# A change to a kernel

A Trainium2 kernel in raw Bass. Each change is traced through the code before it is run; then its result is given, and at the end why.

## The inputs

From the reference program:

~~~python
kernel_name = 'mk_perceiver_d4_seqx_r4_8d9d63'
~~~

The reference program's inputs, by name, type and shape:

~~~text
x: float32 [16, 64, 256]
ctx_1024: float32 [16, 1601, 256]
mask_Bx1x1xS2_fk0: float32 [16, 1, 1, 1601]
mask_BxS2_ik0: int32 [16, 1601]
L0_xattn_Wq: float32 [256, 256]
L0_xattn_bq: float32 [256]
L0_xattn_Wk: float32 [256, 256]
L0_xattn_bk: float32 [256]
L0_xattn_Wv: float32 [256, 256]
L0_xattn_bv: float32 [256]
L0_xattn_Wo: float32 [256, 256]
L0_xattn_bo: float32 [256]
L0_attn_qkv_w: float32 [768, 256]
L0_attn_proj_w: float32 [256, 256]
L0_attn_proj_b: float32 [256]
L0_attn_slopes: float32 [16]
L0_ffn_gate_w: float32 [64, 256]
L0_ffn_gate_bias: float32 [64]
L0_ffn_Wg: float32 [64, 176, 256]
L0_ffn_Wu: float32 [64, 176, 256]
L0_ffn_Wd: float32 [64, 256, 176]
L0_ffn_Sg: float32 [352, 256]
L0_ffn_Su: float32 [352, 256]
L0_ffn_Sd: float32 [256, 352]
L1_xattn_Wq: float32 [256, 256]
L1_xattn_bq: float32 [256]
L1_xattn_Wk: float32 [256, 256]
L1_xattn_bk: float32 [256]
L1_xattn_Wv: float32 [256, 256]
L1_xattn_bv: float32 [256]
L1_xattn_Wo: float32 [256, 256]
L1_xattn_bo: float32 [256]
L1_attn_Wq: float32 [256, 1024]
L1_attn_Wk: float32 [256, 1024]
L1_attn_Wv: float32 [256, 1024]
L1_attn_Wo: float32 [1024, 256]
L1_ffn_fast_b: float32 [16, 16]
L1_ffn_w_fc: float32 [1024, 256]
L1_ffn_w_proj: float32 [256, 1024]
L1_ffn_u: float32 [1024, 16]
L1_ffn_v: float32 [16, 256]
L1_ffn_gate: float32 []
L2_xattn_Wq: float32 [256, 256]
L2_xattn_bq: float32 [256]
L2_xattn_Wk: float32 [256, 256]
L2_xattn_bk: float32 [256]
L2_xattn_Wv: float32 [256, 256]
L2_xattn_bv: float32 [256]
L2_xattn_Wh: float32 [256, 256]
L2_xattn_bh: float32 [256]
L2_attn_lower_bound: float32 [256]
L2_attn_W_in: float32 [256, 768]
L2_attn_b_in: float32 [768]
L2_attn_W_out: float32 [256, 256]
L2_attn_b_out: float32 [256]
L2_attn_gamma: float32 [256]
L2_attn_beta: float32 [256]
L2_ffn_router_w: float32 [256, 14]
L2_ffn_w1: float32 [14, 256, 512]
L2_ffn_b1: float32 [14, 512]
L2_ffn_w2: float32 [14, 512, 256]
L2_ffn_b2: float32 [14, 256]
L3_xattn_Wq: float32 [256, 256]
L3_xattn_bq: float32 [256]
L3_xattn_Wk: float32 [256, 256]
L3_xattn_bk: float32 [256]
L3_xattn_Wv: float32 [256, 256]
L3_xattn_bv: float32 [256]
L3_xattn_Wo: float32 [256, 256]
L3_xattn_bo: float32 [256]
L3_attn_Wq: float32 [256, 256]
L3_attn_bq: float32 [256]
L3_attn_Wk: float32 [256, 256]
L3_attn_bk: float32 [256]
L3_attn_Wv: float32 [256, 256]
L3_attn_bv: float32 [256]
L3_ffn_W1: float32 [1024, 256]
L3_ffn_b1: float32 [1024]
L3_ffn_W2: float32 [256, 1024]
L3_ffn_b2: float32 [256]
L3_ffn_scale: float32 []
~~~

## The kernel

This version passes the check below. Parts that the changes do not touch are left out, as marked.

~~~python
from collections import namedtuple
from contextlib import ExitStack, contextmanager
import numpy as np
import concourse.bass as bass
from concourse import mybir
F32 = mybir.dt.float32
I32 = mybir.dt.int32
F32R = mybir.dt.float32r
ALU = mybir.AluOpType
ACT = mybir.ActivationFunctionType
AX = mybir.AxisListType
P = 128
B, S, D = 16, 64, 256
TOK = B * S
TILES = TOK // P
# ... lines 16 to 25 left out
def stage(nc, names):
    sems = [nc.alloc_semaphore(f"{n}_{nc.next_id()}") for n in names.split()]
# ... lines 28 to 32 left out
def spread(ap, shape):
    return ap.to_broadcast(list(shape))
class Net:
    def __init__(self, nc, dram, ctx):
        self.nc, self.dram = nc, dram
        self.ctx = ctx
        self.x = self.sb("x_tok", [P, TILES, D])
        self.xnT = self.sb("xnT", [P, KC, TOK])
        self.actT = self.sb("actT", [P, KC, TOK])
# ... lines 42 to 48 left out
        self.qT = self.sb("qT", [P, KC, TOK])
# ... lines 50 to 53 left out
        whole = [ctx.enter_context(nc.psum_tensor(f"banks{i}", [P, 2048], F32)) for i in range(2)]
# ... lines 55 to 57 left out
    def eight_chunks(self, name):
        narrow = self.actT
        with self.nc.sbuf_tensor(name, [P, 8, TOK], F32) as self.actT:
            yield
        self.actT = narrow
    def sb(self, name, shape, dt=F32, ctx=None):
        return (ctx or self.ctx).enter_context(self.nc.sbuf_tensor(name, shape, dt))
# ... lines 65 to 142 left out
def refresh(net, tag, add=None, query=None, xn=None):
    nc, d = net.nc, net.dram
    names = ("made biased added stats_ready var_ready std_ready rstd_ready xn_ready turned taken wq_in mask_in q_full "
             "bias_scaled q_ready m_full m_high m_low stored")
    with ExitStack() as mem, stage(nc, names) as (
            block, made, biased, added, stats_ready, var_ready, std_ready, rstd_ready, xn_ready, turned, taken, wq_in,
            mask_in, q_full, bias_scaled, q_ready, m_full, m_high, m_low, stored):
# ... lines 150 to 170 left out
        if query:
            @block.sync
            def _(sp):
# ... lines 174 to 178 left out
                if mask:
                    sp.wait_ge(m_high, 1)
                    sp.wait_ge(m_low, 1)
                    sp.dma_start(query.m_rows, m_parts[:].bitcast(F32)).then_inc(stored, 16)
                    sp.wait_ge(stored, 16)
# ... lines 184 to 222 left out
        def _(dve):
            for t in range(TILES + 1):
# ... lines 225 to 243 left out
                if mask and t == MASK_AT:
# ... lines 245 to 247 left out
                    else:
                        nc.vector.tensor_scalar(m[:], m[:].bitcast(I32), 0.0, -3e38, ALU.is_equal, ALU.mult).then_inc(m_full, 1)
# ... lines 250 to 284 left out
def cross_attention(net, tag, wk, bk, wv, bv, qT, m_rows, ahead):
# ... lines 286 to 299 left out
    with ExitStack() as mem, stage(nc, names) as (
# ... lines 301 to 364 left out
        def _(sp):
            def load_context(b, k):
                sp.dma_start(staged(b, k), d["ctxT"][bass.ds(b, 1), k].rearrange("o p n -> p (o n)")).then_inc(raw_in[k], 16)
            def load_masks(b, u):
                rows = m_rows[bass.ds(b, 1)].rearrange("o r n -> r (o n)")
# ... lines 370 to 408 left out
        def _(pe):
# ... lines 410 to 426 left out
            def scores(b, u, c, g):
# ... lines 428 to 432 left out
                shift = nm[:, c].unsqueeze(1)
# ... lines 434 to 551 left out
        def _(dve):
# ... lines 553 to 579 left out
            def take_v(b, u, n, bank):
                lo, hi = VALUE_TILES[n]
                dve.wait_ge(v_full, VALUES * b + n + 1)
                for t in range(lo, hi):
                    w = P if t < KEY_TILES - 1 else LAST_KEYS
                    heads = v[0:w, u, t].rearrange("p (h x f) -> p h x f", x=3, f=16)[:, :, 0:3:2]
                    ins = nc.vector.tensor_tensor(
                        heads, bank[0:w, (t - lo) * D:(t - lo + 1) * D].rearrange("p (h e f) -> p h e f", e=2, f=16),
                        bvb[0:w].rearrange("p (h e f) -> p h e f", e=2, f=16), ALU.add)
                ins.then_inc(v_taken, 1)
            def divide(b, bank):
# ... lines 591 to 594 left out
                nc.vector.tensor_tensor(net.actT[:, 0:KC, bass.ds(b * S, S)], num[:], rec[:], ALU.mult).then_inc(out_ready, 1)
            def take_q(b, u):
                for e in range(2):
                    nc.vector.tensor_scalar(qb[:, u, :, e * S:(e + 1) * S], qT[:, :, bass.ds(b * S, S)],
# ... lines 599 to 673 left out
def self_attention(net, tag, width, chunks, wts, extra_bias, ahead):
    with ExitStack() as mem:
        F = chunks * P
        qT = net.sb(tag + "_qT", [P, chunks, TOK], ctx=mem)
        kT = net.sb(tag + "_kT", [P, chunks, TOK], ctx=mem)
# ... lines 679 to 725 left out
def rotary_moved(net, tag, chunks, wts, outs):
# ... lines 727 to 732 left out
    with ExitStack() as mem, stage(nc, names) as (
# ... lines 734 to 736 left out
        raw = net.sb(tag + "_raw", [P, RING, TOK], ctx=mem)
        swap = net.sb(tag + "_swap", [P, RING, TOK], ctx=mem)
        part = net.sb(tag + "_part", [P, RING, 2, TOK], ctx=mem)
        def by_batch(a):
            return a.rearrange("p (b s) -> p b s", s=S)
        def table(r):
# ... lines 743 to 778 left out
        def _(dve):
            dve.wait_ge(tab_in, 16)
            for n in range(len(UNITS) + 1):
                if n < len(UNITS):
# ... lines 783 to 785 left out
                    nc.vector.tensor_tensor(by_batch(part[:, n % RING, 0]), by_batch(raw[:, n % RING]), table(0),
                                            ALU.mult).then_inc(multiplied, 1)
                if n:
                    m = n - 1
                    dve.wait_ge(swapped[m % RING], 16 * BLOCKS * (m // RING + 1))
                    nc.vector.tensor_tensor(by_batch(part[:, m % RING, 1]), by_batch(swap[:, m % RING]), table(1),
# ... lines 792 to 798 left out
def attend_pairs(net, tag, width, chunks, wv, extra_bias, qT, kT, ahead):
# ... lines 800 to 805 left out
    with ExitStack() as mem, stage(nc, names) as (
# ... lines 807 to 819 left out
        if extra_bias == "alibi":
            slopes = net.sb(tag + "_slopes", [P, HEADS], ctx=mem)
            bias = net.sb(tag + "_bias", [P, HEADS, S], ctx=mem)
            qm = net.sb(tag + "_qm", [P, 2, chunks, TOK], ctx=mem)
# ... lines 824 to 826 left out
        def place(h):
# ... lines 828 to 830 left out
        def per_head(a):
            return spread(a.unsqueeze(2), (P, HEADS, S))
# ... lines 833 to 841 left out
        def _(pe):
            def scores(n):
# ... lines 844 to 847 left out
                for h in range(HEADS):
                    j, at = place(h)
# ... lines 850 to 910 left out
        def _(dve):
            def shift_scores(n):
# ... lines 913 to 920 left out
                else:
                    nc.vector.scalar_tensor_tensor(sc[:, u], net.ps[0].rearrange("p (h s) -> p h s", s=S), 0.125,
                                                   spread(dist[:].unsqueeze(1), (P, HEADS, S)), ALU.mult,
# ... lines 924 to 933 left out
            def divide(n):
# ... lines 935 to 938 left out
                scale = rs[:, n % 2].rearrange("p (i o) -> p o i", o=2).unsqueeze(3)
# ... lines 940 to 942 left out
            if extra_bias == "alibi":
                nc.vector.tensor_tensor(bias[:], spread(dist[:].unsqueeze(1), (P, HEADS, S)), per_head(slopes[:]),
# ... lines 945 to 978 left out
def causal_attention(net, tag):
# ... lines 980 to 982 left out
    with ExitStack() as mem, stage(nc, names) as (
# ... lines 984 to 990 left out
        qk = net.sb(tag + "_qk", [P, 2, KC, TOK], ctx=mem)
# ... lines 992 to 1125 left out
def rank_below(nc, dve, link, gt, eq, vals, tri, rank, n):
    shape = (P, TILES * n * n)
    for t in range(TILES):
        a = spread(vals[:, t, :].unsqueeze(1), (P, n, n))
        b = spread(vals[:, t, :].unsqueeze(2), (P, n, n))
        nc.vector.tensor_tensor(gt[:, t], a, b, ALU.is_gt)
        link(nc.vector.tensor_tensor(eq[:, t], a, b, ALU.is_equal))
# ... lines 1133 to 1137 left out
def route_groups(net, tag, score, left):
    nc, d = net.nc, net.dram
    E, G, K = 64, 8, 8
    with ExitStack() as mem, stage(nc, "w_in logits sig chain rw_ready") as (
# ... lines 1142 to 1151 left out
        best = net.sb(tag + "_best", [P, TILES, K], ctx=mem)
        tot = net.sb(tag + "_tot", [P, TILES], ctx=mem)
        @block.sync
        def _(sp):
            sp.dma_start(w[:], d["gate_wT"].rearrange("(c p) n -> p c n", p=P)).then_inc(w_in, 16)
            sp.dma_start(gb[:], spread(d["gate_bias"], (P, E))).then_inc(w_in, 16)
            sp.dma_start(tri[:], spread(d["tri8"].unsqueeze(0), (P, G, G))).then_inc(w_in, 16)
# ... lines 1159 to 1171 left out
        def _(dve):
            done = [0]
            def link(ins):
                done[0] += 1
                ins.then_inc(chain, 1)
                dve.wait_ge(chain, done[0])
            dve.wait_ge(w_in, 48)
            dve.wait_ge(sig, 1)
            link(nc.vector.tensor_tensor(choice[:], score[:], spread(gb[:].unsqueeze(1), (P, TILES, E)), ALU.add))
            for t in range(TILES):
                for g in range(G):
                    ins = nc.vector.max(top[:, t, g], choice[:, t, g * 8:(g + 1) * 8])
            link(ins)
# ... lines 1185 to 1187 left out
            link(nc.vector.tensor_tensor(choice[:].rearrange("p t (g e) -> p (t g) e", g=G),
                                         choice[:].rearrange("p t (g e) -> p (t g) e", g=G),
                                         spread(gs[:].rearrange("p t g -> p (t g)").unsqueeze(2), (P, TILES * G, 8)),
                                         ALU.mult))
            for t in range(TILES):
                ins = nc.vector.max(best[:, t], choice[:, t])
            link(ins)
            for t in range(TILES):
                ins = nc.vector.match_replace(left[:, t], best[:, t], choice[:, t], -3e38)
            link(ins)
            link(nc.vector.tensor_scalar(left[:], left[:], -3e38, None, ALU.is_equal))
            link(nc.vector.tensor_tensor(score[:], score[:], left[:], ALU.mult))
            link(nc.vector.tensor_reduce(tot[:], score[:], AX.X, ALU.add))
            link(nc.vector.tensor_scalar(tot[:], tot[:], 1e-20, None, ALU.add))
            link(nc.vector.reciprocal(tot[:], tot[:]))
            link(nc.vector.tensor_tensor(score[:], score[:], spread(tot[:].unsqueeze(2), (P, TILES, E)), ALU.mult))
            nc.vector.tensor_scalar(score[:], score[:], 2.5, None, ALU.mult).then_inc(rw_ready, 1)
            dve.wait_ge(rw_ready, 1)
def routed_experts(net, tag, xn, score, mask, x_rows, y_rows):
    nc, d = net.nc, net.dram
    E, K = 64, 8
    GU, HID = 352, 88
    WIDTH = KC * GU + 2 * D
    SLOTS = 7
    X_RING, Y_RING, BACK = 8, 8, 4
    PAIRED = TILES * K
    SHARED = 2 * TILES
    UNITS = SHARED + ROUTED_TILES
    names = ("const_in shared_in rows_out counted totals_ready chain owner_ready owner_turned tiles_known ones_made ones_used index_known "
             "gu_full silu_done h_ready turned xT_ready h_turned hT_ready down_done shared_added y_ready weighted added "
             + " ".join(f"w_in{s}" for s in range(SLOTS)) + " " + " ".join(f"x_in{s}" for s in range(X_RING)) + " "
             + " ".join(f"stored{s}" for s in range(Y_RING)) + " " + " ".join(f"back{r}" for r in range(BACK)))
    with ExitStack() as mem, stage(nc, names) as (
            block, const_in, shared_in, rows_out, counted, totals_ready, chain, owner_ready, owner_turned, tiles_known, ones_made,
            ones_used, index_known, gu_full, silu_done, h_ready, turned, xT_ready, h_turned, hT_ready, down_done, shared_added, y_ready,
            weighted, added, *sems):
        w_in, sems = sems[:SLOTS], sems[SLOTS:]
# ... lines 1225 to 1231 stand in the diff
        sums = net.sb(tag + "_sums", [P, 2, 2 * E], ctx=mem)
        base = net.sb(tag + "_base", [P, E], ctx=mem)
        begun = net.sb(tag + "_begun", [P, E], ctx=mem)
        owner = net.sb(tag + "_owner", [P, 1], ctx=mem)
        owner_i = net.sb(tag + "_owneri", [1, P], I32, ctx=mem)
        spot = net.sb(tag + "_spot", [P, TILES, E], ctx=mem)
        slot = net.sb(tag + "_slot", [P, TILES, K], ctx=mem)
        slot_i = net.sb(tag + "_sloti", [P, 3, PAIRED], I32, ctx=mem)
        place = net.sb(tag + "_place", [P, 2, PAIRED], ctx=mem)
        pair = net.sb(tag + "_pair", [P, PAIRED + P], ctx=mem)
# ... lines 1242 to 1247 stand in the diff
        ws = net.sb(tag + "_ws", [P, 2, WIDTH], ctx=mem)
        w = net.sb(tag + "_w", [P, SLOTS, WIDTH], ctx=mem)
        xt = net.sb(tag + "_xt", [P, X_RING, D], ctx=mem)
        xT = net.sb(tag + "_xT", [P, 2, KC, P], ctx=mem)
        g = net.sb(tag + "_g", [P, 2, 2 * HID], ctx=mem)
        h = net.sb(tag + "_h", [P, 2, 2 * HID], ctx=mem)
        hT = net.sb(tag + "_hT", [HID, 2, 2, P], ctx=mem)
        y = net.sb(tag + "_y", [P, Y_RING, D], ctx=mem)
        yt = net.sb(tag + "_yt", [P, BACK, K, D], ctx=mem)
        edges, iota = const[:, 0:8], const[:, 8:9]
        x_ps, gu_ps = [net.bank(0), net.bank(1)], [net.bank(2), net.bank(3)]
        h_ps, y_ps = [net.bank(4), net.bank(5)], [net.bank(6), net.bank(7)]
        cum, count = net.bank(0), net.bank(1)
        table = net.bank(0)[:, 0:P]
        def weights(n):
            return ws[:, n % 2] if n < SHARED else w[:, (n - SHARED) % SLOTS]
        def output(n):
            return n // 2 if n < SHARED else TILES + n - SHARED
        def uses(ring, s):
            return (ROUTED_TILES - s + ring - 1) // ring
        @block.sync
        def _(sp):
            def load_weights(j):
                e = sp.value_load(owner_i[0:1, j:j + 1], min_val=0, max_val=E - 1)
                sp.dma_start(w[:, j % SLOTS], d["L0_pack"][bass.ds(e, 1)].rearrange("o p n -> p (o n)")).then_inc(w_in[j % SLOTS], 16)
            sp.dma_start(before[:], d["before"]).then_inc(const_in, 16)
            sp.dma_start(const[:], d["sort_rows"]).then_inc(const_in, 16)
            sp.dma_start(pair[:], d["pair_rows"]).then_inc(const_in, 16)
            sp.dma_start(ws[:], d["L0_shared"].rearrange("s p n -> p s n")).then_inc(shared_in, 16)
            sp.dma_start(x_rows.rearrange("(t p) n -> p t n", p=P), xn[:]).then_inc(rows_out, 16)
            sp.wait_ge(tiles_known, 1)
            for j in range(SLOTS):
                load_weights(j)
            for j in range(SLOTS, ROUTED_TILES):
                sp.wait_ge(down_done, SHARED + j - SLOTS + 1)
                load_weights(j)
            for s in range(Y_RING):
                sp.wait_ge(stored[s], 16 * uses(Y_RING, s))
            for t in range(TILES):
                if t >= BACK:
                    sp.wait_ge(added, K * (t - BACK + 2 - t % 2))
                rows = y_rows[t * P * K:(t + 1) * P * K, :].rearrange("(p k) n -> p (k n)", p=P)
                sp.dma_start(yt[:, t % BACK].rearrange("p k n -> p (k n)"), rows).then_inc(back[t % BACK], 16)
        @block.gpsimd
        def _(pool):
            def gather(j):
# ... lines 1294 to 1305 stand in the diff
            for j in range(X_RING):
                gather(j)
            for j in range(ROUTED_TILES):
                if j + X_RING < ROUTED_TILES:
                    gather(j + X_RING)
                scatter(j)
        @block.tensor
        def _(pe):
            def turn(n):
                j = n - SHARED
                pe.wait_ge(x_in[j % X_RING], 16 * (j // X_RING + 1))
                if j >= 2:
                    pe.wait_ge(xT_ready, j - 1)
                for c in range(KC):
                    last = nc.tensor.transpose(x_ps[j % 2][:, c * P:(c + 1) * P], xt[:, j % X_RING, c * P:(c + 1) * P], net.ident[:])
                last.then_inc(turned, 1)
            def gate_up(n):
                j = n - SHARED
                if j >= 0:
                    pe.wait_ge(w_in[j % SLOTS], 16 * (j // SLOTS + 1))
                    pe.wait_ge(xT_ready, j + 1)
                if n >= 2:
                    pe.wait_ge(h_ready, n - 1)
                for k in range(KC):
                    x = net.xnT[:, k, (n // 2) * P:(n // 2 + 1) * P] if j < 0 else xT[:, j % 2, k]
                    last = nc.tensor.matmul(gu_ps[n % 2][:, 0:GU], x, weights(n)[:, k * GU:(k + 1) * GU], start=(k == 0),
                                            stop=(k == KC - 1))
                last.then_inc(gu_full, 1)
            def turn_hidden(n):
                pe.wait_ge(h_ready, n + 1)
                if n >= 2:
                    pe.wait_ge(hT_ready, n - 1)
                for i in range(2):
                    last = nc.tensor.transpose(h_ps[n % 2][0:HID, i * P:(i + 1) * P], h[:, n % 2, i * HID:(i + 1) * HID], net.ident[:])
                last.then_inc(h_turned, 1)
# ... lines 1341 to 1354 left out
            def index(t):
                pe.wait_ge(ones_made, 2 * t + 2)
                for k in range(K):
                    last = nc.tensor.matmul(table, of_row[:, t % 2, k], of_tile[:, t % 2, k], start=(t == k == 0),
                                            stop=(t == TILES - 1 and k == K - 1))
# ... lines 1360 to 1379 left out
        def _(dve):
            done = [0]
            def link(ins):
                done[0] += 1
                ins.then_inc(chain, 1)
                dve.wait_ge(chain, done[0])
            nc.vector.memset(pre[:, 0], 0.0).then_inc(totals_ready, 1)
            nc.vector.memset(sums[:], 0.0).then_inc(totals_ready, 1)
            dve.wait_ge(totals_ready, 2)
            dve.wait_ge(counted, 1)
            for t in range(TILES):
                link(nc.vector.tensor_tensor(pre[:, t + 1], pre[:, t], count[:, t * E:(t + 1) * E], ALU.add))
            dve.wait_ge(const_in, 48)
            link(nc.vector.tensor_tensor(steps[:], spread(pre[:, TILES].unsqueeze(2), (P, E, 8)),
                                         spread(edges.unsqueeze(1), (P, E, 8)), ALU.is_gt))
            link(nc.vector.tensor_reduce(need[:], steps[:], AX.X, ALU.add))
            link(nc.vector.tensor_copy(sums[:, 0, E:], need[:]))
            for s in range(6):
                a, b = sums[:, s % 2], sums[:, 1 - s % 2]
                link(nc.vector.tensor_tensor(b[:, E:], a[:, E:], a[:, E - (1 << s):2 * E - (1 << s)], ALU.add))
            link(nc.vector.tensor_tensor(base[:], sums[:, 0, E:], need[:], ALU.subtract))
            link(nc.vector.tensor_scalar(begun[:], base[:], iota, None, ALU.is_le))
            nc.vector.tensor_reduce(owner[:], begun[:], AX.X, ALU.add).then_inc(owner_ready, 1)
            link(nc.vector.tensor_tensor(spot[:], cum.rearrange("p (t e) -> p t e", e=E), pre[:, 0:TILES], ALU.add))
            link(nc.vector.tensor_scalar(base[:], base[:], float(P), 1.0, ALU.mult, ALU.add))
            link(nc.vector.tensor_tensor(spot[:], spot[:], spread(base[:].unsqueeze(1), (P, TILES, E)), ALU.add))
            link(nc.vector.tensor_tensor(spot[:], spot[:], mask[:], ALU.mult))
            for t in range(TILES):
                ins = nc.vector.max(slot[:, t], spot[:, t])
            link(ins)
            link(nc.vector.tensor_scalar(slot_i[:, 0], slot[:].rearrange("p t k -> p (t k)"), -1.0, None, ALU.add))
            nc.vector.tensor_scalar(slot_i[:, 1], slot_i[:, 0], 7, None, ALU.logical_shift_right).then_inc(chain, 1)
            link_two = nc.vector.tensor_scalar(slot_i[:, 2], slot_i[:, 0], P - 1, None, ALU.bitwise_and)
            done[0] += 1
            link(link_two)
            link(nc.vector.tensor_copy(place[:], slot_i[:, 1:3]))
            dve.wait_ge(owner_turned, 1)
            nc.vector.tensor_scalar(owner_i[:], count[0:1, 0:P], -1.0, None, ALU.add).then_inc(tiles_known, 1)
            def ones(t):
                if t >= 2:
                    dve.wait_ge(ones_used, t - 1)
                for k in range(K):
                    n = t * K + k
                    ins = nc.vector.tensor_scalar(of_tile[:, t % 2, k], pair[:, PAIRED:], place[:, 0, n:n + 1], pair[:, n:n + 1],
                                                  ALU.is_equal, ALU.mult)
                ins.then_inc(ones_made, 1)
                nc.vector.tensor_tensor(of_row[:, t % 2], spread(pair[:, PAIRED:].unsqueeze(1), (P, K, P)),
# ... lines 1427 to 1435 stand in the diff
                if j >= 2:
                    dve.wait_ge(gu_full, n - 1)
                nc.vector.tensor_copy(xT[:, j % 2], x_ps[j % 2][:, 0:D].rearrange("p (c n) -> p c n", c=KC)).then_inc(xT_ready, 1)
            def multiply(n):
                dve.wait_ge(silu_done, n + 1)
                if n >= 2:
                    dve.wait_ge(h_turned, n - 1)
                nc.vector.tensor_tensor(h[:, n % 2], g[:, n % 2], gu_ps[n % 2][:, 2 * HID:GU], ALU.mult).then_inc(h_ready, 1)
            def take_output(n):
                o = output(n)
                dve.wait_ge(down_done, n + 1)
                if n < SHARED:
                    nc.vector.tensor_tensor(net.x[:, o], net.x[:, o], y_ps[o % 2][:, 0:D], ALU.add).then_inc(shared_added, 1)
                    return
                j = n - SHARED
                if j >= Y_RING:
                    dve.wait_ge(stored[j % Y_RING], 16 * (j // Y_RING))
                nc.vector.tensor_copy(y[:, j % Y_RING], y_ps[o % 2][:, 0:D]).then_inc(y_ready, 1)
            def find_weights(t):
                u = t % 2
                link(nc.vector.tensor_tensor(eq[:, u], spread(spot[:, t].unsqueeze(1), (P, K, E)),
                                             spread(slot[:, t].unsqueeze(2), (P, K, E)), ALU.is_equal))
                link(nc.vector.tensor_tensor(eq[:, u], eq[:, u], spread(score[:, t].unsqueeze(1), (P, K, E)), ALU.mult))
                nc.vector.tensor_reduce(weight[:, t], eq[:, u], AX.X, ALU.add).then_inc(weighted, 1)
            for n in range(-3, UNITS):
                if SHARED <= n + 3 < UNITS:
                    take_rows(n + 3)
                if 0 <= n + 2 < TILES:
                    ones(n + 2)
                if n + 2 == TILES:
                    index()
                if 0 <= n + 2 < UNITS:
                    multiply(n + 2)
                if n >= 0 and (n >= SHARED or n % 2):
                    take_output(n)
# ... lines 1471 to 1474 left out
            for n in range(TILES * K):
                t, k = 2 * (n // (2 * K)) + n % 2, n // 2 % K
# ... lines 1477 to 1482 left out
            dve.wait_ge(added, TILES * K)
# ... lines 1484 to 1500 left out
def top1_experts(net, tag, xn, x_rows, y_rows):
    nc, d = net.nc, net.dram
    E, FC = 14, 4
    o_2, o_b1, o_b2 = KC * FC * P, KC * FC * P + FC * D, KC * FC * P + FC * D + FC
    SLOTS = 6
    PART = 7
    names = ("router_in const_in zero_set cleared logits chain shifted ex weighted counted cum_full tiles_known slots_known "
             "scattered turned xT_ready h_full h_ready y_full y_ready stored added "
             + " ".join(f"w_in{s}" for s in range(SLOTS)) + " " + " ".join(f"x_in{n}" for n in range(TOP1_TILES // PART)) + " "
             + " ".join(f"back{t}" for t in range(TILES)))
    with ExitStack() as mem, stage(nc, names) as (
            block, router_in, const_in, zero_set, cleared, logits, chain, shifted, ex, weighted, counted, cum_full,
            tiles_known, slots_known, scattered, turned, xT_ready, h_full, h_ready, y_full, y_ready, stored, added, *sems):
        w_in, x_in, back = sems[:SLOTS], sems[SLOTS:-TILES], sems[-TILES:]
        rt = net.sb(tag + "_gw", [P, KC, E], ctx=mem)
        before = net.sb(tag + "_before", [P, P], ctx=mem)
        tri = net.sb(tag + "_tri", [P, E, E], ctx=mem)
        const = net.sb(tag + "_const", [P, E + 8 + TOP1_TILES], ctx=mem)
# ... lines 1519 to 1540 left out
        xt = net.sb(tag + "_xt", [P, TOP1_TILES, D], ctx=mem)
# ... lines 1542 to 1545 left out
        desc, edges, iota = const[:, 0:E], const[:, E:E + 8], const[:, E + 8:]
# ... lines 1547 to 1550 left out
        def _(sp):
            sp.dma_start(rt[:], d["router_w"].rearrange("(c p) n -> p c n", p=P)).then_inc(router_in, 16)
            sp.dma_start(const[:], spread(d["sort_const"], (P, E + 8 + TOP1_TILES))).then_inc(const_in, 16)
            sp.dma_start(tri[:], spread(d["tri14"].unsqueeze(0), (P, E, E))).then_inc(const_in, 16)
            sp.dma_start(before[:], d["before"]).then_inc(const_in, 16)
            sp.wait_ge(zero_set, 1)
            sp.dma_start(x_rows.rearrange("(j p) n -> p j n", p=P), spread(zero[:].unsqueeze(1), (P, TOP1_TILES, D))).then_inc(
                cleared, 16)
            sp.wait_ge(tiles_known, 1)
            for j in range(TOP1_TILES + SLOTS):
                if j >= SLOTS:
                    n = j - SLOTS
                    sp.wait_ge(y_ready, n + 1)
                    sp.dma_start(y_rows[n * P:(n + 1) * P, :], y[:, n]).then_inc(stored, 16)
                if j < TOP1_TILES:
                    s = j % SLOTS
                    e = sp.value_load(owner_i[0:1, j:j + 1], min_val=0, max_val=E - 1)
                    sp.dma_start(w[:, s], d["L2_pack"][bass.ds(e, 1)].rearrange("o p n -> p (o n)")).then_inc(w_in[s], 16)
            sp.wait_ge(stored, 16 * TOP1_TILES)
        @block.gpsimd
        def _(pool):
# ... lines 1572 to 1574 left out
            for t in range(TILES):
                pool.indirect_dma_start(x_rows, bass.IndirectOffsetOnAxis(ap=slot_i[:, t:t + 1], axis=0), xn[:, t, :],
                                        None).then_inc(scattered, 16)
            pool.wait_ge(stored, 16 * TOP1_TILES)
            for t in range(TILES):
                pool.indirect_dma_start(yt[:, t, :], None, y_rows,
                                        bass.IndirectOffsetOnAxis(ap=slot_i[:, t:t + 1], axis=0)).then_inc(back[t], 16)
        @block.tensor
        def _(pe):
            def turn(j):
                pe.wait_ge(x_in[j // PART], 16)
                if j >= 2:
                    pe.wait_ge(xT_ready, j - 1)
                for c in range(KC):
                    last = nc.tensor.transpose(x_ps[j % 2][:, c * P:(c + 1) * P], xt[:, j, c * P:(c + 1) * P], net.ident[:])
# ... lines 1590 to 1629 left out
        def _(dve):
            done = [0]
            def link(ins):
                done[0] += 1
                ins.then_inc(chain, 1)
                dve.wait_ge(chain, done[0])
            def each_token(a):
                return spread(a.unsqueeze(2), (P, TILES, E))
# ... lines 1638 to 1641 left out
            link(nc.vector.tensor_tensor(eq[:], lg, each_token(top[:]), ALU.is_equal))
            dve.wait_ge(const_in, 48)
            link(nc.vector.tensor_tensor(eq[:], eq[:], spread(desc.unsqueeze(1), (P, TILES, E)), ALU.mult))
            link(nc.vector.tensor_reduce(first[:], eq[:], AX.X, ALU.max))
            link(nc.vector.tensor_tensor(mask[:], eq[:], each_token(first[:]), ALU.is_equal))
# ... lines 1647 to 1650 left out
            link(nc.vector.tensor_tensor(steps[:], spread(count.unsqueeze(2), (P, E, 8)), spread(edges.unsqueeze(1), (P, E, 8)),
                                         ALU.is_gt))
            link(nc.vector.tensor_reduce(need[:], steps[:], AX.X, ALU.add))
            link(nc.vector.tensor_tensor(below[:], tri[:], spread(need[:].unsqueeze(1), (P, E, E)), ALU.mult))
            link(nc.vector.tensor_reduce(base[:], below[:], AX.X, ALU.add))
            link(nc.vector.tensor_tensor(begun[:], spread(base[0:1].unsqueeze(1), (1, TOP1_TILES, E)),
                                         spread(iota[0:1].unsqueeze(2), (1, TOP1_TILES, E)), ALU.is_le))
# ... lines 1658 to 1660 left out
            link(nc.vector.tensor_tensor(spot[:], pre[:], spread(off[:].unsqueeze(1), (P, TILES, E)), ALU.add))
# ... lines 1662 to 1685 left out
        def _(act):
# ... lines 1687 to 1689 left out
            for n in range(TOP1_TILES // PART):
                rows = x_rows[n * PART * P:(n + 1) * PART * P, :].rearrange("(j p) n -> p j n", p=P)
                act.dma_start(xt[:, n * PART:(n + 1) * PART], rows).then_inc(x_in[n], 16)
            for j in range(TOP1_TILES):
# ... lines 1694 to 1696 left out
                for c in range(FC):
                    ins = nc.scalar.activation(h[:, j % 2, c], h_ps[j % 2][:, c * P:(c + 1) * P], ACT.Gelu,
                                               bias=w[:, j % SLOTS, o_b1 + c:o_b1 + c + 1])
                ins.then_inc(h_ready, 1)
# ... lines 1701 to 1705 left out
def ternary_hidden(net, tag, wprT):
    nc, d = net.nc, net.dram
    R = 16
    MAGIC = 12582912.0
# ... lines 1710 to 1712 left out
    with ExitStack() as mem, stage(nc, names) as (
# ... lines 1714 to 1743 left out
        def _(dve):
            done = [0]
            def link(ins):
                done[0] += 1
                ins.then_inc(chain, 1)
                dve.wait_ge(chain, done[0])
            def rounded(n, h):
# ... lines 1751 to 1756 left out
                for t in range(s.start, s.stop):
                    ins = nc.vector.tensor_scalar(q[n][:, t], w[n][:, t], rs[n][:, t:t + 1], MAGIC, ALU.mult, ALU.add)
                link(ins)
# ... lines 1760 to 1844 left out
def scan_mixer(net, tag, y):
# ... lines 1846 to 1849 left out
    with ExitStack() as mem, stage(nc, names) as (
# ... lines 1851 to 1856 left out
        lam = net.sb(tag + "_lam", [P, 2, TOK], ctx=mem)
        oml = net.sb(tag + "_oml", [P, 2, TOK], ctx=mem)
        u = net.sb(tag + "_u", [P, 2, 2, TOK], ctx=mem)
        fwd = net.sb(tag + "_f", [P, 2, 2, TOK], ctx=mem)
        rev = net.sb(tag + "_r", [P, 2, 2, TOK], ctx=mem)
# ... lines 1862 to 1866 left out
        def lam_at(n):
            return spread(lam[:, :, n * S:n * S + S].unsqueeze(2), (P, 2, 2, S))
        def half_at(buf, a, n):
            return buf[:, a, :, n * S:n * S + S]
        def half_lam_at(a, n):
            return spread(lam[:, a, n * S:n * S + S].unsqueeze(1), (P, 2, S))
# ... lines 1873 to 1960 left out
def lora_ffn(net, tag, out):
    nc, d = net.nc, net.dram
    names = ("w1_in w2_in table_in bias_in cleared ev_picked c_picked e2_picked g_picked ev_made e1_ready c_made c_taken "
             "e2_made e2_ready made taken g_made g_taken p_made biased added stored")
    with ExitStack() as mem, stage(nc, names) as (
            block, w1_in, w2_in, table_in, bias_in, cleared, ev_picked, c_picked, e2_picked, g_picked, ev_made, e1_ready,
            c_made, c_taken, e2_made, e2_ready, made, taken, g_made, g_taken, p_made, biased, added, stored):
# ... lines 1968 to 1990 left out
        def _(sp):
# ... lines 1992 to 1999 left out
            for t in range(TILES):
                sp.wait_ge(added, t + 1)
                sp.dma_start(out[t * P:(t + 1) * P, :], net.x[:, t, :]).then_inc(stored, 16)
            sp.wait_ge(stored, 16 * TILES)
# ... lines 2004 to 2011 left out
        def _(dve):
            for h in range(2):
                for c in range(KC):
                    src = token_rows(c, 1, h).unsqueeze(1)
                    nc.vector.tensor_copy(pick_e1[:, h, c].rearrange("p (x b i) -> p x b i", x=4, i=4),
                                          spread(src, (P, 4, 8, 4))).then_inc(ev_picked, 1)
            for h in range(2):
                for c in range(KC):
                    src = token_rows(c, 2, h).unsqueeze(1)
# ... lines 2021 to 2139 left out
def heads_reshaped(net, tag, scratch):
    nc, d = net.nc, net.dram
    names = "turned taken stored loaded turned_back taken_back"
    with ExitStack() as mem, stage(nc, names) as (block, turned, taken, stored, loaded, turned_back, taken_back):
        a = net.sb(tag + "_a", [P, TILES, D], ctx=mem)
        r = net.sb(tag + "_r", [P, TILES, D], ctx=mem)
        @block.sync
        def _(sp):
            for t in range(TILES):
                sp.wait_ge(taken, t + 1)
                for e in range(2):
                    sp.dma_start(scratch[2 * t + e].rearrange("h s f -> s h f"),
                                 a[e * S:(e + 1) * S, t, :].rearrange("p (h f) -> p h f", f=16)).then_inc(stored, 16)
            sp.wait_ge(stored, 32 * TILES)
            flat = scratch.rearrange("b h s f -> (b h s f)").rearrange("(t p n) -> p t n", p=P, n=D)
            sp.dma_start(r[:], flat).then_inc(loaded, 16)
        @block.tensor
        def _(pe):
            for t in range(TILES):
                for c in range(KC):
                    last = nc.tensor.transpose(net.bank(t)[:, c * P:(c + 1) * P], net.actT[:, c, t * P:(t + 1) * P],
                                               net.ident[:])
                last.then_inc(turned, 1)
            pe.wait_ge(loaded, 16)
            pe.wait_ge(taken, TILES)
            for t in range(TILES):
                for c in range(KC):
                    last = nc.tensor.transpose(net.bank(t)[:, c * P:(c + 1) * P], r[:, t, c * P:(c + 1) * P], net.ident[:])
                last.then_inc(turned_back, 1)
        @block.scalar
        def _(act):
            for t in range(TILES):
                act.wait_ge(turned, t + 1)
                nc.scalar.activation(a[:, t, :], net.bank(t)[:, 0:D], ACT.Copy).then_inc(taken, 1)
            for t in range(TILES):
                act.wait_ge(turned_back, t + 1)
                nc.scalar.activation(net.actT[:, 0:KC, t * P:(t + 1) * P],
                                     net.bank(t)[:, 0:D].rearrange("p (c n) -> p c n", c=KC), ACT.Copy).then_inc(taken_back, 1)
def program(nc, dram, out, only=None):
    with ExitStack() as ctx:
# ... lines 2180 to 2186 stand in the diff
        def query(layer, mask=None):
            pre = f"L{layer}_xattn_"
            return Query(pre + "Wq", pre + "bq", pre + "Wk", mask, m_rows)
        def xattn(layer, wo, bo, masked):
            pre = f"L{layer}_xattn_"
            cross_attention(net, f"x{layer}", pre + "Wk", pre + "bk", pre + "Wv", pre + "bv", net.qT,
                            m_rows if masked else None, (pre + wo, pre + bo))
            return Add(pre + wo, pre + bo)
        refresh(net, "nx0", query=query(0))
        out_of_cross = xattn(0, "Wo", "bo", False)
        refresh(net, "na0", add=out_of_cross)
        self_attention(net, "a0", 16, 2, ["L0_q", "L0_qr", "L0_k", "L0_kr", "L0_v"], "alibi", ("L0_proj", "L0_proj_b"))
        with ExitStack() as mem:
            xn = net.sb("nf0_xn", [P, TILES, D], ctx=mem)
            refresh(net, "nf0", add=Add("L0_proj", "L0_proj_b"), xn=xn)
            score, mask = (net.sb(n, [P, TILES, 64], ctx=mem) for n in ("r0_score", "r0_mask"))
            route_groups(net, "r0", score, mask)
            routed_experts(net, "e0", xn, score, mask, routed_x, routed_y)
        refresh(net, "nx1", query=query(1, "mask_f32"))
        out_of_cross = xattn(1, "Wo", "bo", True)
        refresh(net, "na1", add=out_of_cross)
        with net.eight_chunks("act_a1"), ExitStack() as mem:
            wo = net.sb("pa1_w", [P, 8, D], ctx=mem)
            self_attention(net, "a1", 64, 8, ["L1_q", "L1_k", "L1_v"], "band", ("L1_attn_Wo", None, wo))
            refresh(net, "nf1", add=Add("L1_attn_Wo", None, 8, None, wo))
        with net.eight_chunks("act_f1"), ExitStack() as mem:
            wprT = net.sb("wprT", [P, 8, D], ctx=mem)
            ternary_hidden(net, "th", wprT)
            refresh(net, "nx2", add=Add(None, None, 8, None, wprT, False), query=query(2))
        out_of_cross = xattn(2, "Wh", "bh", False)
        heads_reshaped(net, "xr2", scratch)
        refresh(net, "na2", add=out_of_cross)
        with net.eight_chunks("act_mix"), ExitStack() as mem:
            y = net.sb("mix_y", [P, TILES, D], ctx=mem)
            scan_mixer(net, "sm", y)
            norm(net, "ny2", y, "L2_attn_gamma", "L2_attn_beta", ("L2_attn_W_out", "L2_attn_b_out"))
        with ExitStack() as mem:
            xn = net.sb("nf2_xn", [P, TILES, D], ctx=mem)
            refresh(net, "nf2", add=Add("L2_attn_W_out", "L2_attn_b_out", KC, net.xnT), xn=xn)
            top1_experts(net, "e2", xn, x_rows, y_rows)
# ... lines 2227 to 2235 left out
ROUTED_TILES = (TOK * 8 + 64 * (P - 1)) // P
TOP1_TILES = (TOK + 14 * (P - 1)) // P
def _columns(v, chunks):
    return np.ascontiguousarray(v.reshape(chunks, P).T)
def _rope(head_dim, sections):
    inv = (1.0 / 10000.0 ** (np.arange(0, head_dim, 2, dtype=np.float32) / np.float32(head_dim))).astype(np.float32)
    ang = np.arange(S, dtype=np.float32)[:, None] * inv[None, :]
    j = np.arange(P) % head_dim
    f = ang.T[j % (head_dim // 2)]
    sign = np.where(j < head_dim // 2, -1.0, 1.0).astype(np.float32)[:, None]
    return np.stack([np.cos(f), np.sin(f) * sign], 1).astype(np.float32)
def _rotated(w, head_dim):
    shape = w.shape
    w = w.reshape(shape[0], -1, 2, head_dim // 2)
    return np.ascontiguousarray(w[:, :, ::-1, :].reshape(shape))
def arrange(a):
    f = np.float32
    o = {"x": np.ascontiguousarray(a["x"].reshape(TOK, D))}
    T = lambda m: np.ascontiguousarray(m.T)
    row = lambda v: np.ascontiguousarray(v.reshape(1, -1))
    o["ctxT"] = np.ascontiguousarray(a["ctx_1024"].transpose(0, 2, 1).reshape(B, KC, P, CTX))
    o["mask_f32"] = np.ascontiguousarray(a["mask_Bx1x1xS2_fk0"].reshape(B, CTX))
    o["mask_int"] = np.ascontiguousarray(a["mask_BxS2_ik0"])
    o["ident"] = np.eye(P, dtype=f)
    o["stack2"] = np.concatenate([np.eye(S, dtype=f)] * 2)
    p = np.arange(P)
    o["swap16"] = np.eye(P, dtype=f)[p ^ 16]
    o["parity"] = np.stack([(p // 16 % 2 == 0) * 0.25, (p // 16 % 2 == 1) * 0.25, (p < 64) * 0.125, (p >= 64) * 0.125]
                           + [(p // 16 == m) * 0.25 for m in range(8)]
                           + [p // 16 % 2 == 0, p // 16 % 2 == 1], 1).astype(f)
# ... lines 2266 to 2271 left out
        o[pre + "bv"], o[pre + bo] = row(a[pre + "bv"]), row(a[pre + bo])
    qkv = T(a["L0_attn_qkv_w"])
    o["L0_q"], o["L0_k"], o["L0_v"] = (np.ascontiguousarray(qkv[:, n * D:(n + 1) * D]) for n in range(3))
    blocks = {"L0": [[8 * (i % 2) + 2 * (i // 2) + half for i in range(8)] for half in range(2)],
              "L1": [[4 * (i % 4) + 2 * half + i // 4 for i in range(8)] for half in range(2)]}
    def value_columns(m, layer):
        m = m.reshape(D, HEADS, -1)
        return np.ascontiguousarray(np.stack([m[:, b].reshape(D, -1) for b in blocks[layer]]))
    def output_rows(m, layer):
        return np.ascontiguousarray(m.reshape(HEADS, -1, D)[sum(blocks[layer], [])].reshape(-1, D))
    o["L0_v"] = value_columns(o["L0_v"], "L0")
    o["L0_qr"], o["L0_kr"] = _rotated(o["L0_q"], 16), _rotated(o["L0_k"], 16)
    o["L0_proj"], o["L0_proj_b"] = output_rows(T(a["L0_attn_proj_w"]), "L0"), row(a["L0_attn_proj_b"])
    heads = np.arange(16).reshape(2, 4, 2).transpose(1, 0, 2).reshape(-1)
    o["slopes"] = row(a["L0_attn_slopes"][heads])
    pos = np.arange(S, dtype=f)
    diff = pos[None, :] - pos[:, None]
    o["L1_v"] = value_columns(np.ascontiguousarray(a["L1_attn_Wv"]), "L1")
    o["a0_dist"] = np.concatenate([np.minimum(diff, 0.0) * 8.0] * 2).astype(f)
    o["a0_rope"] = _rope(16, 2)
    for n, w in (("q", "Wq"), ("k", "Wk")):
        o["L1_" + n] = np.ascontiguousarray(a["L1_attn_" + w])
    o["L1_attn_Wo"] = output_rows(a["L1_attn_Wo"], "L1")
    o["a1_dist"] = np.concatenate([np.where(np.abs(diff) <= S // 4, 0.0, NEG)] * 2).astype(f)
    o["a1_rope"] = _rope(64, 2)
    o["gate_wT"], o["gate_bias"] = T(a["L0_ffn_gate_w"]), row(a["L0_ffn_gate_bias"])
    o["tri8"] = np.tril(np.ones((8, 8), f), -1)
    o["tri14"] = np.tril(np.ones((14, 14), f), -1)
    def by_expert(gate, up, down):
        n = gate.shape[0]
        both = np.concatenate([gate.transpose(0, 2, 1), up.transpose(0, 2, 1)], 2).reshape(n, KC, P, 352)
        both = both.transpose(0, 2, 1, 3).reshape(n, P, -1)
        rows = down.transpose(0, 2, 1).reshape(n, 2, 88, D).transpose(0, 2, 1, 3).reshape(n, 88, -1)
        return np.concatenate([both, np.pad(rows, ((0, 0), (0, P - 88), (0, 0)))], 2).astype(f)
    o["L0_pack"] = by_expert(a["L0_ffn_Wg"], a["L0_ffn_Wu"], a["L0_ffn_Wd"])
    o["L0_shared"] = by_expert(a["L0_ffn_Sg"].reshape(2, 176, D), a["L0_ffn_Su"].reshape(2, 176, D),
# ... lines 2308 to 2314 stand in the diff
    b2 = np.repeat(a["L2_ffn_b2"].reshape(14, 1, D), P, 1)
    o["L2_pack"] = np.ascontiguousarray(np.concatenate([w1, w2, b1, b2], 2).astype(f))
    o["sort_const"] = np.concatenate([14 - np.arange(14), P * np.arange(8), np.arange(TOP1_TILES)]).astype(f).reshape(1, -1)
    o["before"] = np.triu(np.ones((P, P), f), 1)
    o["router_w"] = np.ascontiguousarray(a["L2_ffn_router_w"])
    o["L1_ffn_w_fc"], o["L1_ffn_w_proj"] = (np.ascontiguousarray(a["L1_ffn_" + n]) for n in ("w_fc", "w_proj"))
    o["L1_ffn_v"], o["L1_ffn_fbT"], o["L1_ffn_uT"] = np.ascontiguousarray(a["L1_ffn_v"]), T(a["L1_ffn_fast_b"]), T(a["L1_ffn_u"])
    o["L1_ffn_gate"] = a["L1_ffn_gate"].reshape(1, 1)
    split = lambda m: m.reshape(*m.shape[:-1], -1, P, 2)
    o["L2_attn_W_in"] = np.ascontiguousarray(np.moveaxis(split(a["L2_attn_W_in"]), -1, -2).reshape(D, 6 * P))
    o["L2_attn_b_in"] = np.ascontiguousarray(np.moveaxis(split(a["L2_attn_b_in"]), -1, -2).reshape(6, P).T)
    for n, k in (("lower_bound", "lb"), ("gamma", "gamma"), ("beta", "beta")):
        o["L2_attn_" + k] = np.ascontiguousarray(a["L2_attn_" + n].reshape(P, 2))
    o["L2_attn_W_out"] = np.ascontiguousarray(a["L2_attn_W_out"].reshape(P, 2, D).transpose(1, 0, 2).reshape(D, D))
    o["L2_attn_b_out"] = row(a["L2_attn_b_out"])
    for w in ("Wq", "Wk", "Wv"):
        o["L3_attn_" + w] = T(a["L3_attn_" + w])
    o["L3_attn_bq"], o["L3_attn_bk"] = _columns(a["L3_attn_bq"], KC), _columns(a["L3_attn_bk"], KC)
    o["L3_attn_bv"] = row(a["L3_attn_bv"])
    blk, q = p // S, p % S
    o["causal"] = np.where((blk[:, None] == blk[None, :]) & (q[None, :] <= q[:, None]), 0.0, NEG).astype(f)
    o["L3_ffn_W1T"], o["L3_ffn_W2T"] = T(a["L3_ffn_W1"]), T(a["L3_ffn_W2"])
    o["L3_ffn_b1"], o["L3_ffn_b2"] = _columns(a["L3_ffn_b1"], 8), row(a["L3_ffn_b2"])
    o["L3_ffn_scale"] = a["L3_ffn_scale"].reshape(1, 1)
    o["own_rows"] = (p[:, None] % 32 // 4 == np.arange(HALF)[None, :] // S).astype(f)
    o["own_tile"] = (p[:, None] % 8 // 4 == p[None, :] // S).astype(f)
    o["m4"] = (p[:, None] % 4 == np.arange(4)[None, :]).astype(f)
    return o
def kernel(**inputs):
    import concourse.bacc as bacc
    from concourse.bass_utils import run_bass_kernel_spmd as run
    nc = bacc.Bacc("TRN2", target_bir_lowering=False, num_devices=1)
    arrays, dram = {}, {}
    for name, v in arrange({k: np.asarray(v) for k, v in inputs.items()}).items():
        arrays["in_" + name] = v
        dram[name] = nc.dram_tensor("in_" + name, v.shape, mybir.dt.from_np(v.dtype), kind="ExternalInput").ap()
    out = nc.dram_tensor("out_x", (TOK, D), F32, kind="ExternalOutput").ap()
    program(nc, dram, out)
    r = run(nc, [arrays], core_ids=[0])
    return r.results[0]["out_x"].reshape(B, S, D)
~~~

## The check

Each version is built for the chip and then run in the instruction-level simulator with its race detector on. The run must end, and the outputs must be finite and agree with the reference within bounds. A version can fail by a data race, a semaphore race, a deadlock, NaN or inf, wrong values, a read of memory that it has not written, or a refusal by the build. The simulator fills memory that was never written with NaN and refuses most reads of bytes that still belong to an earlier tile. The race detector takes semaphore waits and drains, with what follows from them, as order. Queue order serves between TensorE's matmuls and transposes, except in the row-tile case below; on another engine it does not order a compute instruction's write after an earlier compute instruction's read, whatever the distance. It also counts as data races, when nothing orders them, two engines on one PSUM bank and 32-partition quadrant, reads included; two matmuls from different row tiles of one tiling mode into one bank and quadrant; and two Pool instructions in which different Q7 cores both read or both write the same 16 partitions, the cores being counted from each operand's start partition. A wait on an engine's compute instruction covers its earlier compute instructions. Most reads of SBUF or PSUM bytes last written under another tensor's name are refused, padding included.

## Change 1, to the kernel above

~~~diff
--- before.py
+++ after.py
@@ -1225,7 +1225,7 @@
         x_in, sems = sems[:X_RING], sems[X_RING:]
         stored, back = sems[:Y_RING], sems[Y_RING:]
         before = net.sb(tag + "_before", [P, P], ctx=mem)
-        const = net.sb(tag + "_const", [P, 9], ctx=mem)
+        const = net.sb(tag + "_const", [P, 10], ctx=mem)
         pre = net.sb(tag + "_pre", [P, TILES + 1, E], ctx=mem)
         steps = net.sb(tag + "_steps", [P, E, 8], ctx=mem)
         need = net.sb(tag + "_need", [P, E], ctx=mem)
@@ -1242,6 +1242,7 @@
         of_tile = net.sb(tag + "_oftile", [P, 2, K, P], ctx=mem)
         of_row = net.sb(tag + "_ofrow", [P, 2, K, P], ctx=mem)
         to_pair = net.sb(tag + "_topair", [P, P], I32, ctx=mem)
+        spare = net.sb(tag + "_spare", [P, P], ctx=mem)
         to_token = net.sb(tag + "_totoken", [P, P], I32, ctx=mem)
         eq = net.sb(tag + "_eq", [P, 2, K, E], ctx=mem)
         weight = net.sb(tag + "_weight", [P, TILES, K], ctx=mem)
@@ -1294,12 +1295,12 @@
                 s = j % X_RING
                 if j >= X_RING:
                     pool.wait_ge(turned, j - X_RING + 1)
-                pool.indirect_dma_start(xt[:, s], None, x_rows, bass.IndirectOffsetOnAxis(ap=to_token[:, j:j + 1], axis=0), bounds_check=TOK - 1, oob_is_err=False).then_inc(x_in[s], 16)
+                pool.indirect_dma_start(xt[:, s], None, x_rows, bass.IndirectOffsetOnAxis(ap=to_token[:, j:j + 1], axis=0)).then_inc(x_in[s], 16)
             def scatter(j):
                 s = j % Y_RING
                 pool.wait_ge(y_ready, j + 1)
                 pool.indirect_dma_start(y_rows, bass.IndirectOffsetOnAxis(ap=to_pair[:, j:j + 1], axis=0), y[:, s],
-                                        None, bounds_check=TOK * K - 1, oob_is_err=False).then_inc(stored[s], 16)
+                                        None).then_inc(stored[s], 16)
             nc.gpsimd.memset(xt[:], 0.0).then_inc(rows_out, 1)
             pool.wait_ge(rows_out, 17)
             pool.wait_ge(index_known, 1)
@@ -1427,9 +1428,9 @@
                                         spread(place[:, 1, t * K:(t + 1) * K].unsqueeze(2), (P, K, P)), ALU.is_equal).then_inc(ones_made, 1)
             def index():
                 dve.wait_ge(ones_used, TILES)
-                link(nc.vector.tensor_scalar(to_pair[:], table, -1.0, None, ALU.add))
-                link(nc.vector.tensor_scalar(to_pair[:], to_pair[:], 2 * TOK * K - 1, None, ALU.bitwise_and))
-                nc.vector.tensor_scalar(to_token[:], to_pair[:], 3, None, ALU.logical_shift_right).then_inc(index_known, 1)
+                link(nc.vector.tensor_scalar(spare[:], table, 0.0, const[:, 9:10], ALU.is_equal, ALU.mult))
+                link(nc.vector.scalar_tensor_tensor(to_pair[:], table, -1.0, spare[:], ALU.add, ALU.add))
+                nc.vector.tensor_scalar(to_token[:], to_pair[:], 3, TOK - 1, ALU.logical_shift_right, ALU.bitwise_and).then_inc(index_known, 1)
             def take_rows(n):
                 j = n - SHARED
                 dve.wait_ge(turned, j + 1)
@@ -2180,7 +2181,7 @@
         net = Net(nc, dram, ctx)
         scratch = nc.dram_tensor("heads_scratch", (B, HEADS, S, 16), F32, kind="Internal").ap()
         routed_x = nc.dram_tensor("routed_x", (TOK, D), F32, kind="Internal").ap()
-        routed_y = nc.dram_tensor("routed_y", (TOK * 8, D), F32, kind="Internal").ap()
+        routed_y = nc.dram_tensor("routed_y", (TOK * 8 + P, D), F32, kind="Internal").ap()
         x_rows, y_rows = (nc.dram_tensor(n, (TOP1_TILES * P, D), F32, kind="Internal").ap() for n in ("x_rows", "y_rows"))
         m_rows = nc.dram_tensor("mask_rows", (B, 2, CTX), F32, kind="Internal").ap()
         load_all(net)
@@ -2308,7 +2309,7 @@
                                a["L0_ffn_Sd"].reshape(D, 2, 176).transpose(1, 0, 2))
     pairs = 8 * np.arange(TOK).reshape(TILES, P, 1) + np.arange(1, 9)
     o["pair_rows"] = np.concatenate([pairs.transpose(1, 0, 2).reshape(P, -1), np.tile(np.arange(P), (P, 1))], 1).astype(f)
-    o["sort_rows"] = np.concatenate([np.tile(P * np.arange(8), (P, 1)), p[:, None]], 1).astype(f)
+    o["sort_rows"] = np.concatenate([np.tile(P * np.arange(8), (P, 1)), p[:, None], p[:, None] + TOK * 8 + 1], 1).astype(f)
     w1 = a["L2_ffn_w1"].reshape(14, KC, P, 512).transpose(0, 2, 1, 3).reshape(14, P, -1)
     w2 = a["L2_ffn_w2"].reshape(14, 4, P, D).transpose(0, 2, 1, 3).reshape(14, P, -1)
     b1 = a["L2_ffn_b1"].reshape(14, 4, P).transpose(0, 2, 1)
~~~

### Trace

1. The hunks in order.
 - `const` grows from `[P, 9]` to `[P, 10]`.
 - A new SBUF tensor `spare`, `[P, P]` fp32, takes 512 bytes per partition.
 - `gather` and `scatter` lose `bounds_check` and `oob_is_err=False`; touched are `xt`, `x_rows`, `y_rows`, `x_in`, `stored`.
 - `index()` makes `to_pair` from `table`, `spare` and `const[:, 9:10]`, and `to_token` by a shift and a mask.
 - `routed_y` grows from 8192 rows to 8192 + 128 = 8320.
 - `sort_rows` gains a column `p + 8193`.

2. Shapes of the constant. `sort_rows` concatenates 8 columns, `p`, and `p + TOK * 8 + 1`, giving `[128, 10]`, which matches `const`. `edges, iota = const[:, 0:8], const[:, 8:9]` keep their columns. The DMA of `const` is one of three that raise `const_in`, and DVE has passed `dve.wait_ge(const_in, 48)` before `steps`, long before `index()`. The new column is written and waited for.

3. Who writes `spare`? The first linked instruction writes all `[P, P]` of it; `link` then waits on `chain`, so the second instruction reads it complete. The number of links in `index()` stays two, and `done` counts them itself, so `chain` stays consistent. The third instruction reads `to_pair` after the second link's wait.

4. Operand legality. The first instruction has one PSUM tensor, `table`, and a `[P, 1]` fp32 pointer scalar in SBUF. The second has `table` in PSUM and `spare` in SBUF, so only one tensor input comes from PSUM; the Trainium skill's PSUM page allows at most one. Outputs are in SBUF. The third combines two raw-bit operations on int32 input and output, with integers 3 and 1023; `slot_i` already uses both operations separately with integer immediates. No mix of arithmetic and bitwise operations appears within one instruction.

5. Is bank 0 safe while `table` is read twice? `x_ps[0]` is also bank 0, and `turn` waits on `x_in[j % X_RING]`. The gathers behind that follow `pool.wait_ge(index_known, 1)`, which the third instruction raises after both reads have been waited for through `chain`. The transposes therefore cannot begin early.

6. Values for an occupied slot. `pair_rows` holds pair number plus one, 1 to 8192, so `table` is 1 to 8192 and `spare` is 0. `to_pair` becomes 0 to 8191, and the shift by 3 gives tokens 0 to 1023; the mask 1023 changes nothing. All integers are far below 2^24, so fp32 holds them.

7. Values for an empty slot. `table` sums products containing a zero factor, so it is 0. Then `spare = p + 8193` and `to_pair = 0 - 1 + p + 8193 = 8192 + p`. The greatest is 8319, inside the 8320 rows. `to_token` is `(8192 + p) >> 3 = 1024 + p // 8`, masked to `p // 8`, 0 to 15. Without the bounds check every index is still in range. Before the change these were 16383 and 2047, both skipped by the bounds check.

8. Does the extra gathered data harm the result? Empty rows of `xt` now hold rows of `xn` for tokens 0 to 15, already stored to `x_rows` under `rows_out` 17. They pass through the expert rows independently, and the result goes to rows 8192 and up. The reload `y_rows[t * P * K:(t + 1) * P * K, :]` ends at row 8192 when t = 7. No spare row is read. The values of the output should stay right.

9. Duplicate indices within one scatter? Column `j` of `to_pair` has the value `8192 + p` on partition p, and the real pairs are distinct. The DMA page's rule about unique indices in one scatter holds.

10. Duplicate rows between different scatters? The row depends on p only, not on j. `ROUTED_TILES = (8192 + 64 * 127) // 128 = 16320 // 128 = 127` tiles give 16256 slots, of which 8192 are occupied, leaving 8064 empty ones over 128 spare rows. The average is 63 writes per spare row across 127 tiles, so some p is empty in at least 63 tiles.

11. What orders two scatters? Scatter 0 waits `y_ready` ≥ 1 and raises `stored[0]`; scatter 1 waits `y_ready` ≥ 2 and raises `stored[1]`. `y_ready` comes from the copy into `y`, which precedes the scatter, not from its completion. A middle trip: scatter 60 follows `take_output` for j = 60, which waited `stored[4]` ≥ 16 * 7 = 112, seven completions covering j = 4, 12, ..., 52. The `stored` waits cover none of scatters 53 to 59. Trip 126 likewise covers up to 118 and leaves 119 to 125 open.

12. Could `gather` supply the order? Pool runs `gather(j + X_RING)` before `scatter(j)`, which waits `turned` ≥ j + 1. That is progress of PE, not of an output DMA. The SP wait on `stored[s]` comes only after all weight loads and serves the reload. Both DMAs leave the Pool queue, but the Trainium skill's DMA page says that DMAs on the same engine or queue are not ordered, and only the completion semaphore gives order.

13. Must two colliding scatters lie within such a window? A gap of at least 8 between writers of one row permits at most 16 writers among 127 tiles. Step 10 gives at least 63 for some row. Hence, on any routing, two scatters fewer than 8 tiles apart write the same spare row with nothing ordering them. Before the change empty slots wrote nothing, and occupied pair rows were distinct, so unordered scatters were disjoint.

14. Would a coarse view of indirect writes matter? The earlier version had many unordered scatters into one DRAM tensor and passed, so whole-tensor overlap is not what is reported. Either actual rows are compared, which catches this overlap, or indirect destinations are not compared, which would let it through. The printed code does not settle which, though the check names data races without excepting rows that nobody reads.

15. Remaining places. Final waits of `16 * uses(Y_RING, s)` still match one increment of 16 per scatter. The SBUF growth of about 516 bytes is small, and the total cannot be formed from the printed parts.

16. Arithmetic, bounds, initialisation and operand rules all close. The one fault is the write after write on spare rows 8192 to 8319 of `routed_y`, between scatters less than eight apart, certain for any routing. The forecast is a data race; the remaining doubt is whether the detector resolves indirect rows in DRAM.

Verdict before the run: it fails with a data race (chance of passing: 30 in 100).

### Result

The version failed with a data race.

~~~text
RaceCondition: Single-core race (core 0)
WRITE(routed_y) without proper synchronization with prior op WRITE(routed_y) that updates stored2_13659 to 16, but this WRITE only waited on stored2_13659 >= 0. Both are SDMA packets (numbered per (queue, engine) ring, over the whole run, in the order their producers registered them): prior is packet #13 on SWDGE queue 0 (qPoolDynamic) engine 2; current is packet #19 on SWDGE queue 0 (qPoolDynamic) engine 2: same ring (engine 2), but no packet from #13 up to (not including) #19 carries DMB or WB, and a bit on the later packet itself orders nothing before it. Remedy: DMB or WB on the earlier pa [cut]
Prior Instruction I-15648 :  PL DMACopy out=[dt.float32@routed_y_set:[[256, 8320], [1, 256]]] in=[dt.float32@e0_y_set+512:[[2048, 128], [1, 256]], dt.int32@e0_topair_set+2:[[128, 128], [1, 1]], R[Pool_last_index_15646]] queue=qPoolDynamic mode=Copy oob_is_err=True cce_op=AluOpType.bypass single_packet=False ant_dge_precooked=False  update:S[stored2_13659]+=16
Current Instruction I-15672 :  PL DMACopy out=[dt.float32@routed_y_set:[[256, 8320], [1, 256]]] in=[dt.float32@e0_y_set+1280:[[2048, 128], [1, 256]], dt.int32@e0_topair_set+5:[[128, 128], [1, 1]], R[Pool_last_index_15670]] queue=qPoolDynamic mode=Copy oob_is_err=True cce_op=AluOpType.bypass single_packet=False ant_dge_precooked=False  update:S[stored5_13662]+=16
~~~

## Trying a fix

Step 13, with steps 10 and 11, found this fault. The message's prior I-15648 is `scatter(2)` (column `+2`, `stored2`) and its current I-15672 is `scatter(5)` (column `+5`, `stored5`). Both write a spare row of `routed_y`, and the current one waited `stored2` only for 0. Each empty slot needs its own row; the message's tail is cut.

~~~diff
--- before.py
+++ after.py
@@ -1429,5 +1429,6 @@
             def index():
                 dve.wait_ge(ones_used, TILES)
-                link(nc.vector.tensor_scalar(spare[:], table, 0.0, const[:, 9:10], ALU.is_equal, ALU.mult))
+                link(nc.vector.tensor_scalar(spare[:], pair[:, PAIRED:], float(P), const[:, 9:10], ALU.mult, ALU.add))
+                link(nc.vector.scalar_tensor_tensor(spare[:], table, 0.0, spare[:], ALU.is_equal, ALU.mult))
                 link(nc.vector.scalar_tensor_tensor(to_pair[:], table, -1.0, spare[:], ALU.add, ALU.add))
                 nc.vector.tensor_scalar(to_token[:], to_pair[:], 3, TOK - 1, ALU.logical_shift_right, ALU.bitwise_and).then_inc(index_known, 1)
@@ -2182,5 +2183,5 @@
         scratch = nc.dram_tensor("heads_scratch", (B, HEADS, S, 16), F32, kind="Internal").ap()
         routed_x = nc.dram_tensor("routed_x", (TOK, D), F32, kind="Internal").ap()
-        routed_y = nc.dram_tensor("routed_y", (TOK * 8 + P, D), F32, kind="Internal").ap()
+        routed_y = nc.dram_tensor("routed_y", (TOK * 8 + P * P, D), F32, kind="Internal").ap()
         x_rows, y_rows = (nc.dram_tensor(n, (TOP1_TILES * P, D), F32, kind="Internal").ap() for n in ("x_rows", "y_rows"))
         m_rows = nc.dram_tensor("mask_rows", (B, 2, CTX), F32, kind="Internal").ap()
~~~

An empty slot now gets row 8192 + 128 * j + p, at most 24575 of 24576 rows, so no two scatters share a row. The masked token stays within 0 to 1023 and fp32 is exact. SBUF does not grow, and `link` counts its extra instruction. Remaining risks are a left-out reader of `chain` and a second fault behind the race. That the message names scatters 2 and 5, not 0 and 1, suggests that actual rows are compared. Chance of passing: 88 in 100.

The patched version passed the check.

The patched version passed: with row `8192 + 128 * j + p` for each empty slot, no two scatters share a row, so the patch cures the fault for the check and adds no wait between scatters; its one new wait is on `chain`, inside `link`. It was not run on a chip. The change stays whole; given up are 16256 more rows of `routed_y` and one more linked DVE instruction in `index()`. The guess about a left-out reader of `chain` met no fault in the run. That each empty slot needs its own row was too strict: scatters eight or more apart are already ordered through `stored` and `y_ready`, so rows that repeat only every eight tiles would also keep unordered scatters apart (not run).

## Why change 1 failed

The deciding rule is in the message and on the Trainium skill's DMA page: one ring does not order two writes; the completion semaphore does. In the original kernel `bounds_check=TOK * K - 1, oob_is_err=False` dropped the empty slots, and the occupied rows were distinct.

A chip's output would not be harmed by this overlap (not run): the writes are plain copies, and the reload stops before row 8192, so no spare row is read.

On a chip. Only the checker objects to this; by the code and the pages no harm to the result on a chip follows (not run).

The trace in hindsight. The forecast was right. Step 13 decided it, on steps 10 to 12, and the scatters in the message are three apart, inside the window of eight. Step 14 left open whether indirect rows are compared; the message settles that these writes are compared, and the pass with distinct rows agrees with a comparison by actual row. Step 15 left the space total open for lack of lines; the change was built and run, and the patched version adds no SBUF tensor to it.

To carry over. When a bounds check that dropped padding slots is replaced by spare destination rows, check that the spare row differs between every two scatters that no completion semaphore orders, as well as within one scatter, even if nobody reads those rows.
